# A change to a kernel

A Trainium2 kernel in raw Bass. Each change is traced through the code before it is run; then its result is given, and at the end why.

## The inputs

From the reference program:

~~~python
kernel_name = 'mk_adaln_d2_jaxref_r8_ace0a3'
~~~

The reference program's inputs, by name, type and shape:

~~~text
L0_attn_x: float32 [1, 1024, 512]
L0_attn_A_log: float32 [512, 16]
L0_attn_D: float32 [512]
L0_attn_x_proj_w: float32 [48, 512]
L0_attn_dt_proj_w: float32 [512, 16]
L0_attn_dt_proj_b: float32 [512]
L0_ffn_base_W: float32 [512, 512]
L0_ffn_base_b: float32 [512]
L0_ffn_router_W: float32 [15, 512]
L0_ffn_router_b: float32 [15]
L0_ffn_A: float32 [8, 16, 512]
L0_ffn_B: float32 [8, 512, 16]
L0_ffn_expert_map: int32 [15]
L0_c: float32 [1, 512]
L0_wmod: float32 [512, 3072]
L1_attn_w_attn: float32 [512, 1536]
L1_attn_b_attn: float32 [1536]
L1_attn_w_proj: float32 [512, 512]
L1_attn_b_proj: float32 [512]
L1_ffn_w_gate: float32 [1376, 512]
L1_ffn_w_up: float32 [1376, 512]
L1_ffn_w_down: float32 [512, 1376]
L1_c: float32 [1, 512]
L1_wmod: float32 [512, 3072]
~~~

## The kernel

This version passes the check below. Parts that the changes do not touch are left out, as marked.

~~~python
import math
from contextlib import ExitStack
import numpy as np
import concourse.bass as bass
from concourse import mybir
SQRT_HALF = 0.5 ** 0.5
P = 128
T, D = 1024, 512
NT, DC = T // P, D // P
HALF = 512
NS, RANK = 16, 16
E, R, NR = 8, 16, 15
NH, HD = 32, 16
GH = 4
NG = NH // GH
INTER = 1376
IC = (INTER + P - 1) // P
EPS = 1e-5
MAGIC = 12582912.0
LOW = -3e38
ATT_K = 96
ATT_R = 3
ATT_A = 24
ATT_S = ATT_K + ATT_A
ATT_ALL = ATT_S + ATT_R
PARTS_Q = (0, 0, 1, 1, 0, 2)
PARTS_K = (0, 1, 0, 1, 2, 0)
# ... lines 28 to 31 left out
ALU = mybir.AluOpType
ACT = mybir.ActivationFunctionType
AX = mybir.AxisListType.X
UNITS = (
# ... lines 36 to 41 left out
UNIT_COLS = (1024, 1024, 1024, 1024, 512)
UNIT_AT = (0, 1024, 2048, 3072, 4096)
NU = len(UNITS)
FU = NU * GH
SPIECES = tuple((i, k0, min(512, (i + 1) * P - k0)) for i in range(NT) for k0 in (0, 512) if k0 < (i + 1) * P)
NP1 = len(SPIECES)
NPG = NP1 * GH
S_FROM, S_STEP, R_AT = 0, 3, 17
def program(nc, a, out):
    ctx = ExitStack()
    with ctx:
        KB = 1024
        base = 16512
        def at(name, kb, shape, dt=F32, off=0):
            return nc.alloc_sbuf_tensor_at(name, shape, dt, offset=base + int(kb * KB) + off)
        x_tok = at("x_tok", 0, [P, NT, D])
# ... lines 58 to 62 left out
        def tiny(name, shape, dt=F32):
            n = int(np.prod(shape[1:])) * (2 if dt == BF16 else 4)
            t = nc.alloc_sbuf_tensor_at(name, shape, dt, offset=base + small[0])
            small[0] += (n + 31) // 32 * 32
            assert small[0] <= 30 * KB
            return t
# ... lines 69 to 88 left out
        F_AT, H_AT, WP_AT, G_AT = 32, 80, 96, 104
# ... lines 90 to 92 left out
        OT = at("OT", F_AT + 43, [P, T])
        hT = at("hT", H_AT, [P, DC, T])
        AO = at("AO", H_AT, [P, NT, D])
# ... lines 96 to 104 left out
        RG = G_AT + 72
        sp_log = at("sp_log", RG, [P, DC, HALF])
        sp_exp = at("sp_exp", RG + 8, [P, DC, HALF])
        sp_w = at("sp_w", RG + 16, [P, DC, HALF])
        dA = at("dA", RG, [P, DC, HALF])
        dBx = at("dBx", RG + 8, [P, DC, HALF])
        hs = at("hs", RG + 16, [P, 2, HALF])
        hC = at("hC", RG + 20, [P, 2, HALF])
        B_sb = at("B_sb", RG + 24, [P, 2, HALF])
        dtin = at("dtin", WP_AT, [RANK, T])
        BCs = at("BCs", WP_AT + 4, [96, T], BF16)
        zb = at("zb", WP_AT + 6, [P, HALF], BF16)
        mid = at("mid", WP_AT + 7, [2 * NS, HALF], BF16)
        lgt = at("lgt", RG, [P, NT, NR])
        prb = at("prb", RG + 1, [P, NT, NR])
# ... lines 120 to 131 left out
        hwT = at("hwT", G_AT + 44, [P, T])
        yst = at("yst", G_AT + 48, [P, 2, D])
        bbc = at("bbc", G_AT + 52, [P, D])
        qkf = at("qkf", G_AT + 40, [P, 2, HALF])
        qkp = at("qkp", G_AT + 44, [P, 3, 3, HALF], BF16)
        vbc = at("vbc", G_AT + 54, [P, D])
        V = at("V", G_AT + 68, [P, NT, D])
        prob = at("prob", G_AT, [P, 4608])
        stack = at("stack", G_AT + 20, [P, 2, 2, GH, T], BF16)
        negm = at("negm", G_AT + 52, [P, P], BF16)
        Vp = at("Vp", G_AT + 84, [P, 2, NT, GH, 32])
        mrow = at("mrow", G_AT + 92, [P, 2, GH, NT])
        rr = at("rr", G_AT + 92, [P, GH * NT], off=256)
        rd = at("rd", G_AT + 92, [GH * NT, P], off=512)
        r3 = at("r3", G_AT + 93, [GH * NT, 3, P], BF16)
        rec = at("rec", G_AT + 94, [P, 2, 4, GH])
        AOT = at("AOT", G_AT, [P, DC, T])
        bpc = at("bpc", G_AT + 66, [P, D])
        wd = at("wd", G_AT + 24, [P, IC, D])
        inter = at("inter", G_AT + 56, [P, IC, T])
        f_e = at("f_e", G_AT, [P, 2, HALF])
        f_r = at("f_r", G_AT + 4, [P, 2, HALF])
        f_y = at("f_y", G_AT + 8, [P, 2, HALF])
        f_s = at("f_s", G_AT + 12, [P, 2, HALF])
        f_m = at("f_m", G_AT + 16, [P, 2, HALF])
        f_a = at("f_a", G_AT + 20, [P, 2, HALF])
        ps = ctx.enter_context(nc.psum_tensor("ps", [P, 8, HALF], F32))
        parts_dram = nc.dram_tensor("parts_dram", (3, 2 * D, T), BF16, kind="Internal").ap()
        sems = {}
        def sem(name):
            if name not in sems:
                sems[name] = ctx.enter_context(nc.semaphore(name))
            return sems[name]
        for n in ("in_c in_x in_id in_misc in_l0 in_lf in_attn in_proj in_gu in_down in_att "
                  "c_exp c_silu mod_acc mod_mm mod_done negA setup "
                  "ln_ve ln_rstd ln_norm ln_tr ln_hT "
                  "xp_mm xp_dt xp_bc dt_mm sp_e sp_w sp_act sp_lo sp_dve sp_free "
                  "b_mm c_mm b_evac da_done dbx_done scan_done st_done hc_done sum_done y_done ym yt "
                  "x0 ar_mm r_soft r_exp hw_done hw_tr hw_evac f0_mm f0_y x1 x1pre bias0 "
                  "qk_mm qk_evac qk_split v_mm v_done "
                  "s_mm m_done rr_max r_part rec_done r_rdy rt_mm rt_evac st_mm exp_done pv_done ot_evac ot_tr ao_done vp_rdy vp_init "
                  "aot_tr aot_evac pj_mm pj_y x2 x2pre bias1 "
                  "g_mm f_exp f_sgn f_y0 f_out dn_mm dn_y0 dn_sgn dn_y dn_done out_dma dchain pchain achain").split():
            sem(n)
        in_wm = [[sem(f"in_wm{l}{k}") for k in range(DC)] for l in range(2)]
        qk_wr = [sem(f"qk_wr{i}") for i in range(3)]
        stk = [[sem(f"stk{i}{a_}") for a_ in range(2)] for i in range(2)]
        rrow = [sem(f"rrow{i}") for i in range(2)]
        S = sems
        block = ctx.enter_context(nc.Block())
        def half(h):
            return slice(h * HALF, (h + 1) * HALF)
        def tile(t):
            return slice(t * P, (t + 1) * P)
        def groups(eng, body):
            body(0, 0, False)
            body(1, 1, False)
            with eng.Fori(1, NG // 2 - 1) as m:
                body(m * 2, 0, False)
                body(m * 2 + 1, 1, False)
            body(NG - 2, 0, False)
            body(NG - 1, 1, True)
        def first(g):
            return isinstance(g, int) and g == 0
        def scan_turns(eng, body):
            for h in range(2):
                body(h, 0, h == 0, False)
                with eng.Fori(1, NS // 2 - 1) as m:
                    body(h, m, False, False)
                body(h, NS // 2 - 1, False, True)
        def M_of(i):
            return min(P, INTER - (i % IC) * P)
        def sign(act, i, M):
            act.wait_ge(S["f_y0"], i + 1)
            if i >= 2:
                act.wait_ge(S["f_out"], i - 1)
            act.activation(f_s[0:M, i % 2, :], f_y[0:M, i % 2, :], ACT.Sign, scale=-1.0).then_inc(S["f_sgn"], 1)
        @block.sync
        def _(sp):
            def load(dst, src, s):
                sp.dma_start(dst, src).then_inc(s, 16)
            load(cc[:], a["c"], S["in_c"])
            load(x_tok[:], a["x"], S["in_x"])
            load(identf[:], a["ident"], S["in_id"])
            for k in range(DC):
                load(wmod[:, k, :], a["wmod0"][k * P:(k + 1) * P, :], in_wm[0][k])
            misc = [(sel[:].bitcast(U16), a["sel"]), (nA[:], a["A_log"]), (dtb[:], a["dt_b"]), (Dp[:], a["D"]),
                    (bqk[:], a["b_qk"]), (identb[:].bitcast(U16), a["identb"])]
            for dst, src in misc:
                load(dst, src, S["in_misc"])
            load(xpw[:], a["xpw"].rearrange("(k p) n -> p k n", p=P), S["in_l0"])
            load(dtw[:], a["dtw"], S["in_l0"])
            load(wbase[:], a["wbase"].rearrange("(k p) n -> p k n", p=P), S["in_lf"])
            load(war[:], a["war"].rearrange("(k p) n -> p k n", p=P), S["in_lf"])
            load(wlb[:], a["wlb"], S["in_lf"])
            load(wattn[:], a["wattn"].rearrange("(k p) n -> p k n", p=P), S["in_attn"])
            sp.wait_ge(S["mod_mm"], 1)
            for k in range(DC):
                load(wmod[:, k, :], a["wmod1"][k * P:(k + 1) * P, :], in_wm[1][k])
            sp.wait_ge(S["x0"], NT)
            for dst, src in ((lower[:], a["lower"]), (eidx[:], a["eidx"]), (emapi[:], a["emap"].partition_broadcast(P)),
                             (rb[:], a["router_b"].partition_broadcast(P)), (bbc[:], a["base_b"].partition_broadcast(P))):
                load(dst, src, S["bias0"])
            sp.wait_ge(S["mod_mm"], 2)
            load(wg[:], a["wg"].rearrange("(k p) n -> p k n", p=P), S["in_gu"])
            load(wu[:], a["wu"].rearrange("(k p) n -> p k n", p=P), S["in_gu"])
            load(wproj[:], a["wproj"].rearrange("(k p) n -> p k n", p=P), S["in_proj"])
            sp.wait_ge(S["x1"], NT)
            load(vbc[:], a["b_v"].partition_broadcast(P), S["bias1"])
            load(bpc[:], a["b_proj"].partition_broadcast(P), S["bias1"])
            for i in range(16):
                sp.wait_ge(S["qk_split"], i + 1)
                ob, h = i // 2, i % 2
                for part in range(3):
                    sp.dma_start(parts_dram[part, ob * P:(ob + 1) * P, half(h)], qkp[:, i % 3, part, :]) \
                      .then_inc(qk_wr[i % 3], 16)
            for i in range(3):
                sp.wait_ge(qk_wr[i], 16 * 3 * len(range(i, 16, 3)))
            sp.wait_ge(S["v_done"], NT)
            sp.wait_ge(S["qk_evac"], 16)
            load(negm[:].bitcast(U16), a["negm"], S["in_att"])
            for s in range(2):
                for j in range(GH):
                    load(stack[ATT_K:ATT_S, s, 0, j, :].bitcast(U16), a["qconst"], S["in_att"])
                    load(stack[ATT_S:ATT_ALL, s, 1, j, :].bitcast(U16), a["kones"], S["in_att"])
            def load_stack(g, s, a_):
                pair = slice(2 * a_, 2 * a_ + 2)
                for o, order in ((0, PARTS_Q), (1, PARTS_K)):
                    for b, part in enumerate(order):
                        src = parts_dram[part, bass.ds(g * (GH * HD) + (o * D + a_ * 2 * HD), 2 * HD), :]
                        load(stack[16 * b:16 * b + 16, s, o, pair, :],
                             src.rearrange("(h d) t -> d h t", d=HD), stk[s][a_])
                load(stack[ATT_K:ATT_S, s, 1, pair, :].bitcast(U16),
                     a["alibi"][bass.ds(g * GH + 2 * a_, 2), :, :].rearrange("h r t -> r h t"), stk[s][a_])
            def load_shift(g, s):
                sp.wait_ge(S["rt_evac"], g + 1)
                for r in range(3):
                    load(stack[ATT_S + r:ATT_S + r + 1, s, 0, :, :]
                         .rearrange("o h (i c) -> o (h i) c", c=P), r3[:, r, :], rrow[s])
# ... lines 271 to 274 left out
            def attention(g, s, last):
                if last:
                    return
                if not (isinstance(g, int) and g == 0):
                    sp.wait_ge(S["st_mm"], g * FU)
                load_stack(g + 1, 1 - s, 1)
                if not (isinstance(g, int) and g + 2 >= NG):
                    sp.wait_ge(S["st_mm"], g * FU + FU // 2)
                    load_stack(g + 2, s, 0)
                load_shift(g + 1, 1 - s)
# ... lines 285 to 289 left out
            for t in range(NT):
                sp.wait_ge(S["dn_done"], t + 1)
                sp.dma_start(out[tile(t), :], x_tok[:, t, :]).then_inc(S["out_dma"], 16)
            sp.wait_ge(S["out_dma"], 16 * NT)
        @block.gpsimd
        def _(pool):
            n = [0]
            def link(ins):
                n[0] += 1
                ins.then_inc(S["pchain"], 1)
                pool.wait_ge(S["pchain"], n[0])
# ... lines 301 to 304 left out
            def ln_rstd(l, h):
                pool.wait_ge(S["ln_ve"], 2 * l + h + 1)
                pool.tensor_tensor(rstd[:, 4 * h:4 * h + 4], veps[:, 4 * h:4 * h + 4], mhalf[:, 0:4], ALU.pow) \
                    .then_inc(S["ln_rstd"], 1)
            def pre_add(l, s, row):
                for t in range(NT):
                    pool.wait_ge(S["ln_norm"], NT * l + t + 1)
                    pool.tensor_tensor(x_tok[:, t, :], x_tok[:, t, :], row, ALU.add).then_inc(S[s], 1)
            def add_out(sy, sx, spre):
                for t in range(NT):
                    pool.wait_ge(S[sy], t + 1)
                    pool.wait_ge(S[spre], t + 1)
                    pool.tensor_tensor(x_tok[:, t, :], x_tok[:, t, :], yst[:, t % 2, :], ALU.add) \
                        .then_inc(S[sx], 1)
            ln_rstd(0, 0)
            ln_rstd(0, 1)
            for i in range(2 * DC):
                h, c = i // DC, i % DC
                if c == 0:
                    for c_ in range(DC):
                        pool.wait_ge(S["sp_e"], DC * h + c_ + 1)
                        pool.tensor_tensor(uT[:, c_, half(h)], sp_exp[:, c_, :], uT[:, c_, half(h)], ALU.subtract) \
                            .then_inc(S["sp_lo"], 1)
                pool.wait_ge(S["sp_dve"], i + 1)
                link(pool.tensor_tensor(dtT[:, c, half(h)], dtT[:, c, half(h)], sp_log[:, c, :], ALU.add))
                pool.tensor_tensor(uT[:, c, half(h)], dtT[:, c, half(h)], hT[:, c, half(h)], ALU.mult) \
                    .then_inc(S["sp_free"], 1)
            pool.wait_ge(S["sp_free"], 2 * DC)
            def scan(h, m, first_, last):
                for o in range(2):
                    N = m * 2 + (16 * h + o)
                    pool.wait_ge(S["b_evac"], N + 1)
                    for c in range(DC):
                        if not (first_ and o == 0):
                            pool.wait_ge(S["scan_done"], N * DC + (c - 3))
                        pool.tensor_tensor(dBx[:, c, :], uT[:, c, half(h)], B_sb[:, o, :], ALU.mult) \
                            .then_inc(S["dbx_done"], 1)
# ... lines 342 to 351 left out
            pool.wait_ge(S["v_done"], NT)
            link(pool.memset(Vp[:, :, :, :, HD:32], 0.0))
            link(pool.memset(Vp[:, :, :, :, HD:HD + 1], 1.0))
            pool.wait_ge(S["in_att"], 16 * (1 + 2 * 2 * GH))
            pool.wait_ge(S["in_misc"], 16 * 6)
            def values(g, s):
                if not (isinstance(g, int) and g < 2):
                    pool.wait_ge(S["pv_done"], g * FU - FU)
                pool.tensor_copy(Vp[:, s, :, :, 0:HD],
                                 V[:, :, bass.ds(g * (GH * HD), GH * HD)]
                                 .rearrange("p t (h d) -> p t h d", d=HD)).then_inc(S["vp_rdy"], 1)
            values(0, 0)
            def attention(g, s, last):
                if last:
                    return
                values(g + 1, 1 - s)
            groups(pool, attention)
            add_out("pj_y", "x2", "x2pre")
            ln_rstd(3, 0)
            ln_rstd(3, 1)
        @block.scalar
        def _(act):
            n = [0]
            def link(ins):
                n[0] += 1
                ins.then_inc(S["achain"], 1)
                act.wait_ge(S["achain"], n[0])
            A_ = act.activation
            act.wait_ge(S["in_c"], 16)
            A_(ce[:], cc[:], ACT.Exp, scale=-1.0).then_inc(S["c_exp"], 1)
            def ln_out(l, layer, jshift, jscale):
                for h in range(2):
                    act.wait_ge(S["ln_tr"], NT * l + 4 * h + 4)
                    if h == 0:
                        act.wait_ge(S["mod_done"], layer + 1)
                    for c in range(DC):
                        A_(hT[:, c, half(h)], ps[:, 4 * h + c, :], ACT.Identity,
                           scale=modc[:, layer, jscale, c:c + 1], bias=modc[:, layer, jshift, c:c + 1]) \
                            .then_inc(S["ln_hT"], 1)
            act.wait_ge(S["in_misc"], 16 * 6)
            A_(nA[:], nA[:], ACT.Exp).then_inc(S["negA"], 1)
            ln_out(0, 0, 0, 1)
            for h in range(2):
                for c in range(DC):
                    i = DC * h + c
                    act.wait_ge(S["dt_mm"], i + 1)
                    if h:
                        act.wait_ge(S["sp_free"], c + 1)
                    link(A_(sp_log[:, c, :], ps[:, 4 * h + c, :], ACT.Abs, bias=dtb[:, c:c + 1]))
                    link(A_(sp_exp[:, c, :], sp_log[:, c, :], ACT.Exp, scale=-1.0))
                    A_(uT[:, c, half(h)], sp_exp[:, c, :], ACT.Square, scale=SQRT_HALF).then_inc(S["sp_e"], 1)
                for c in range(DC):
                    act.wait_ge(S["sp_w"], DC * h + c + 1)
                    A_(sp_log[:, c, :], sp_w[:, c, :], ACT.Ln).then_inc(S["sp_act"], 1)
            act.wait_ge(S["sp_free"], 2 * DC)
            act.wait_ge(S["negA"], 2)
            def scan(h, m, first_, last):
                for o in range(2):
                    N = m * 2 + (16 * h + o)
                    act.wait_ge(S["b_mm"], N + 1)
                    if not first_:
                        act.wait_ge(S["dbx_done"], N * DC - 4)
                    A_(B_sb[:, o, :], ps[:, 6 + o, :], ACT.Copy).then_inc(S["b_evac"], 1)
                    for c in range(DC):
                        if not (first_ and o == 0):
                            act.wait_ge(S["scan_done"], N * DC + (c - 3))
                        A_(dA[:, c, :], dtT[:, c, half(h)], ACT.Exp,
                           scale=nA[:, bass.ds(m * 2 + (o + c * NS), 1)]).then_inc(S["da_done"], 1)
            scan_turns(act, scan)
            ln_out(1, 0, 3, 4)
            act.wait_ge(S["r_soft"], 1)
            A_(prb[:], lgt[:], ACT.Exp).then_inc(S["r_exp"], 1)
            for b in range(2):
                act.wait_ge(S["hw_tr"], 4 * b + 4)
                A_(hwT[:, half(b)], ps[:, b, :], ACT.Copy).then_inc(S["hw_evac"], 1)
            ln_out(2, 1, 0, 1)
            for i in range(16):
                act.wait_ge(S["qk_mm"], i + 1)
                if i >= 2:
                    act.wait_ge(S["qk_split"], i - 1)
                A_(qkf[:, i % 2, :], ps[:, i % 4, :], ACT.Identity, bias=bqk[:, i // 2:i // 2 + 1],
                   scale=1.0 / HD if i < 8 else 1.0).then_inc(S["qk_evac"], 1)
            def attention(g, s, last):
                for f in range(FU):
                    u = f % NU
                    act.wait_ge(S["st_mm"], g * FU + (f + 1))
                    if not (first(g) and f < NU):
                        act.wait_ge(S["pv_done"], g * FU + (f - NU + 1))
                    b0 = 2 + 2 * (f % 2)
                    nb = UNIT_COLS[u] // HALF
                    A_(prob[:, UNIT_AT[u]:UNIT_AT[u] + UNIT_COLS[u]].rearrange("p (b c) -> p b c", b=nb),
                       ps[:, b0:b0 + nb, :], ACT.Exp).then_inc(S["exp_done"], 1)
                act.wait_ge(S["pv_done"], g * FU + FU)
                if not first(g):
                    act.wait_ge(S["ot_tr"], g * 2)
                for b in range(2):
                    A_(OT[:, half(b)], ps[:, 6 + b, :], ACT.Copy).then_inc(S["ot_evac"], 1)
            groups(act, attention)
            for h in range(2):
                act.wait_ge(S["aot_tr"], 4 * h + 4)
                for c in range(DC):
                    A_(AOT[:, c, half(h)], ps[:, 4 * h + c, :], ACT.Copy).then_inc(S["aot_evac"], 1)
            ln_out(3, 1, 3, 4)
            for i in range(2 * IC):
                ib, s = i % IC, i % 2
                M = min(P, INTER - ib * P)
                act.wait_ge(S["g_mm"], i + 1)
                if i >= 2:
                    act.wait_ge(S["f_y0"], i - 1)
                A_(f_e[0:M, s, :], ps[0:M, 2 * s, :], ACT.Exp, scale=-1.0).then_inc(S["f_exp"], 1)
                if i >= 1:
                    sign(act, i - 1, M_of(i - 1))
            sign(act, 2 * IC - 1, M_of(2 * IC - 1))
            for t in range(NT):
                act.wait_ge(S["dn_y0"], t + 1)
                if t >= 2:
                    act.wait_ge(S["dn_y"], t - 1)
                A_(f_s[:, t % 2, :], f_y[:, t % 2, :], ACT.Sign, scale=-1.0).then_inc(S["dn_sgn"], 1)
        @block.tensor
        def _(pe):
            mm = pe.matmul
            def ln_transpose(l, h):
                for t in range(4 * h, 4 * h + 4):
                    pe.wait_ge(S["ln_norm"], NT * l + t + 1)
                    for c in range(DC):
                        ins = pe.transpose(ps[:, 4 * h + c, (t % 4) * P:(t % 4 + 1) * P],
                                           xn[:, t % 2, c * P:(c + 1) * P], identf[:])
                    ins.then_inc(S["ln_tr"], 1)
            def modulations(layer, cols, rows, bank):
                pe.wait_ge(S["mod_acc"], layer + 1)
                for j in cols:
                    for c in range(DC):
                        mm(ps[:, bank, j * DC + c:j * DC + c + 1], wmod[:, 0, j * D + c * P:j * D + (c + 1) * P],
                           ones[:, 0:1], start=True, stop=True)
                for r, j in enumerate(rows):
                    ins = mm(ps[:, bank + 1 + r, :], ones[:], wmod[:, 0, j * D:(j + 1) * D], start=True, stop=True)
                ins.then_inc(S["mod_mm"], 1)
            pe.wait_ge(S["in_id"], 16)
            pe.wait_ge(S["setup"], 3)
            ln_transpose(0, 0)
            modulations(0, (0, 1, 2, 3, 4), (5,), 6)
            pe.wait_ge(S["mod_done"], 1)
            ln_transpose(0, 1)
            pe.wait_ge(S["in_l0"], 32)
            for h in range(2):
                pe.wait_ge(S["ln_hT"], 4 * h + 4)
                for k in range(DC):
                    ins = mm(ps[0:64, 4 * h, :], xpw[:, k, :], hT[:, k, half(h)], start=(k == 0), stop=(k == DC - 1))
                ins.then_inc(S["xp_mm"], 1)
                pe.wait_ge(S["xp_dt"], h + 1)
                for c in range(DC):
                    mm(ps[:, 4 * h + c, :], dtw[:, c * P:(c + 1) * P], dtin[:, half(h)], start=True, stop=True) \
                        .then_inc(S["dt_mm"], 1)
            def broadcast(h, n, o, guarded):
                N = n + 16 * h
                if guarded:
                    pe.wait_ge(S["b_evac"], N - 1)
                mm(ps[:, 6 + o, :], sel[:, bass.ds(n, 1)].to_broadcast([96, P]), BCs[:, half(h)],
                   start=True, stop=True).then_inc(S["b_mm"], 1)
                if guarded:
                    pe.wait_ge(S["hc_done"], N * DC - 4)
                mm(ps[:, 4 + o, :], sel[:, bass.ds(n + NS, 1)].to_broadcast([96, P]), BCs[:, half(h)],
                   start=True, stop=True).then_inc(S["c_mm"], 1)
            def scan(h, m, first_, last):
                if isinstance(m, int) and m == 0:
                    if h == 0:
                        pe.wait_ge(S["in_misc"], 16 * 6)
                        pe.wait_ge(S["xp_bc"], 2)
                        pe.wait_ge(S["sp_dve"], 2 * DC)
# ... lines 521 to 527 left out
                for o in range(2):
                    N = m * 2 + (16 * h + o)
# ... lines 530 to 548 left out
            ln_transpose(1, 1)
            pe.wait_ge(S["in_lf"], 48)
            pe.wait_ge(S["ln_hT"], 16)
            for t in range(NT):
# ... lines 553 to 556 left out
            def base_out(t):
                for k in range(DC):
                    mm(ps[:, 4 + t % 4, :], hT[:, k, tile(t)], wbase[:, k, :], start=(k == 0), stop=False)
            def lora_out(t):
                mm(ps[:, 4 + t % 4, :], hwT[:, tile(t)], wlb[:], start=False, stop=True).then_inc(S["f0_mm"], 1)
            for t in range(4):
                base_out(t)
# ... lines 564 to 578 left out
            ln_transpose(2, 1)
            pe.wait_ge(S["in_attn"], 16)
            pe.wait_ge(S["ln_hT"], 24)
            for i in range(16):
# ... lines 583 to 595 left out
            def shift_transpose(g):
                pe.wait_ge(S["r_rdy"], g + 1)
                pe.transpose(ps[0:GH * NT, 0, 0:P], rr[:], identf[:]).then_inc(S["rt_mm"], 1)
            def stack_waits(s, g, n):
                return (g - s) * (8 * n) + 16 * n
            pe.wait_ge(S["qk_evac"], 16)
            pe.wait_ge(S["v_done"], NT)
            pe.wait_ge(S["in_att"], 16 * (1 + 2 * 2 * GH))
            def scores(g, s, p):
                j, (i, k0, w) = p // NP1, SPIECES[p % NP1]
# ... lines 606 to 619 left out
            def transposed_scores(g, s, f):
# ... lines 621 to 632 left out
                ins.then_inc(S["st_mm"], 1)
            def weighted_values(g, s, f, beside=None):
                j, u = f // NU, f % NU
                if f == 0:
# ... lines 637 to 651 left out
            def attention(g, s, last):
                for f in range(FU):
# ... lines 654 to 662 left out
                    if ahead:
                        if S_STEP > 3 and len(UNITS[(f - 2) % NU]) != 2:
                            scores(g + 1, 1 - s, p + 2)
                        scores(g + 1, 1 - s, p + S_STEP - 1)
                    if not last and f == R_AT:
                        shift_transpose(g + 1)
                weighted_values(g, s, FU - 2)
                weighted_values(g, s, FU - 1)
                for b in range(2):
# ... lines 672 to 678 left out
                    for t in range(4):
                        ins = pe.transpose(ps[:, 1 - b, tile(t)], OT[:, (4 * b + t) * P:(4 * b + t + 1) * P], identf[:])
                    ins.then_inc(S["ot_tr"], 1)
            groups(pe, attention)
            pe.wait_ge(S["ao_done"], 2 * NG)
            for h in range(2):
                for t in range(4 * h, 4 * h + 4):
# ... lines 686 to 688 left out
                    ins.then_inc(S["aot_tr"], 1)
            pe.wait_ge(S["in_proj"], 16)
            for t in range(NT):
                pe.wait_ge(S["aot_evac"], 4 if t < 4 else 8)
                if t >= 4:
                    pe.wait_ge(S["pj_y"], t - 3)
                for k in range(DC):
                    ins = mm(ps[:, t % 4, :], AOT[:, k, tile(t)], wproj[:, k, :], start=(k == 0), stop=(k == DC - 1))
                ins.then_inc(S["pj_mm"], 1)
            pe.wait_ge(S["x2"], NT)
            ln_transpose(3, 0)
            ln_transpose(3, 1)
            pe.wait_ge(S["in_gu"], 32)
            for i in range(2 * IC):
                h, ib, s = i // IC, i % IC, i % 2
                M = M_of(i)
                pe.wait_ge(S["ln_hT"], 28 + 4 * h)
                if i >= 2:
                    pe.wait_ge(S["f_y0"], i - 1)
                for b, w in ((0, wg), (1, wu)):
                    for k in range(DC):
                        ins = mm(ps[0:M, 2 * s + b, :], w[:, k, ib * P:ib * P + M], hT[:, k, half(h)],
                                 start=(k == 0), stop=(k == DC - 1))
                ins.then_inc(S["g_mm"], 1)
            pe.wait_ge(S["in_down"], 32)
            for t in range(NT):
                pe.wait_ge(S["f_out"], IC * (t // 4 + 1))
                if t >= 4:
                    pe.wait_ge(S["dn_y"], t - 3)
                for k in range(IC):
                    M = M_of(k)
                    ins = mm(ps[:, 4 + t % 4, :], inter[0:M, k, tile(t)], wd[0:M, k, :],
                             start=(k == 0), stop=(k == IC - 1))
                ins.then_inc(S["dn_mm"], 1)
        @block.vector
        def _(v):
            n = [0]
            def link(ins):
                n[0] += 1
                ins.then_inc(S["dchain"], 1)
                v.wait_ge(S["dchain"], n[0])
            ts, tt, stt = v.tensor_scalar, v.tensor_tensor, v.scalar_tensor_tensor
            def ln_norm(l, h):
                for t in range(4 * h, 4 * h + 4):
                    v.bn_stats(stats[:, t, :], x_tok[:, t, :]).then_inc(S["dchain"], 1)
                    n[0] += 1
                v.wait_ge(S["dchain"], n[0])
                for t in range(4 * h, 4 * h + 4):
                    v.bn_aggr(mv[:, t, :], stats[:, t, :]).then_inc(S["dchain"], 1)
                    n[0] += 1
                v.wait_ge(S["dchain"], n[0])
                ts(veps[:, 4 * h:4 * h + 4], mv[:, 4 * h:4 * h + 4, 1], EPS, None, ALU.add).then_inc(S["ln_ve"], 1)
                v.wait_ge(S["ln_rstd"], 2 * l + h + 1)
                for t in range(4 * h, 4 * h + 4):
                    if not (l == 0 and t < 2):
                        v.wait_ge(S["ln_tr"], NT * l + t - 1)
                    ts(xn[:, t % 2, :], x_tok[:, t, :], mv[:, t, 0:1], rstd[:, t:t + 1], ALU.subtract, ALU.mult) \
                        .then_inc(S["ln_norm"], 1)
            def mod_sum(layer):
                v.wait_ge(in_wm[layer][0], 16)
                link(ts(wmod[:, 0, :], wmod[:, 0, :], sc[:, layer, 0:1], None, ALU.mult))
                for k in range(1, DC):
                    v.wait_ge(in_wm[layer][k], 16)
                    ins = stt(wmod[:, 0, :], wmod[:, k, :], sc[:, layer, k:k + 1], wmod[:, 0, :], ALU.mult, ALU.add)
                    if k < DC - 1:
                        link(ins)
                ins.then_inc(S["mod_acc"], 1)
            def gate(dst, src, tmp):
                link(ts(tmp, src, 0.0, 2.0, ALU.is_ge, ALU.mult))
                link(stt(dst, tmp, 1.0, src, ALU.subtract, ALU.mult))
                link(ts(dst, dst, 0.25, None, ALU.max))
                link(stt(dst, tmp, 1.0, dst, ALU.subtract, ALU.mult))
            v.wait_ge(S["in_c"], 16)
            v.wait_ge(S["c_exp"], 1)
            link(ts(ce[:], ce[:], 1.0, None, ALU.add))
            link(v.reciprocal(ce[:], ce[:]))
            link(tt(sc[:], cc[:], ce[:], ALU.mult))
            v.wait_ge(S["in_x"], 16)
            ln_norm(0, 0)
            mod_sum(0)
# ... lines 769 to 775 left out
            link(ts(bqk[:, 0:4], bqk[:, 0:4], 1.0 / HD, None, ALU.mult))
            ts(nA[:], nA[:], -1.0, None, ALU.mult).then_inc(S["negA"], 1)
            ts(modc[:, 0, 4, :], modc[:, 0, 4, :], 1.0, None, ALU.add).then_inc(S["mod_done"], 1)
            ln_norm(0, 1)
            v.wait_ge(S["in_misc"], 16 * 6)
            bcf = wrk[0:32, :]
            for h in range(2):
# ... lines 783 to 793 left out
                for c in range(DC):
                    v.wait_ge(S["sp_e"], DC * h + c + 1)
                    ts(sp_w[:, c, :], sp_exp[:, c, :], 1.0, None, ALU.add).then_inc(S["sp_w"], 1)
                for c in range(DC):
                    ts(dtT[:, c, half(h)], ps[:, 4 * h + c, :], dtb[:, c:c + 1], 0.0, ALU.add, ALU.max)
# ... lines 799 to 806 left out
            def scan(h, m, first_, last):
                def contribution(o, c):
                    N = m * 2 + (16 * h + o)
                    v.wait_ge(S["scan_done"], N * DC + (c + 1))
                    if h == 0:
                        v.tensor_copy(state[:, bass.ds(m * 2 + (o + c * NS), 1)], hs[:, c % 2, HALF - 1:HALF]) \
                            .then_inc(S["st_done"], 1)
                    v.wait_ge(S["c_mm"], N + 1)
                    if not (first_ and o == 0 and c < 2):
                        v.wait_ge(S["sum_done"], N * DC + (c - 1))
                    tt(hC[:, c % 2, :], hs[:, c % 2, :], ps[:, 4 + o, :], ALU.mult).then_inc(S["hc_done"], 1)
                before = None
                for o in range(2):
                    N = m * 2 + (16 * h + o)
# ... lines 821 to 832 left out
                if last:
# ... lines 834 to 838 left out
                    for t in range(4):
                        v.wait_ge(S["yt"], 4 * h + t + 1)
                        tt(x_tok[:, 4 * h + t, :], x_tok[:, 4 * h + t, :], ps[:, t, :], ALU.add).then_inc(S["x0"], 1)
                    if h == 0:
                        v.wait_ge(S["st_done"], DC * NS)
# ... lines 844 to 857 left out
            link(v.reduce_max(mx, lgt[:], AX))
            tt(lgt[:], lgt[:], mx.unsqueeze(2).to_broadcast([P, NT, NR]), ALU.subtract).then_inc(S["r_soft"], 1)
            v.wait_ge(S["r_exp"], 1)
            link(v.reduce_sum(sm, prb[:], AX))
# ... lines 862 to 892 left out
            def gated(mmsem, ysem, xsem, bank, g):
                for t in range(NT):
                    v.wait_ge(S[mmsem], t + 1)
                    if t >= 2:
                        v.wait_ge(S[xsem], t - 1)
                    tt(yst[:, t % 2, :], ps[:, bank + t % 4, :], g[:], ALU.mult).then_inc(S[ysem], 1)
# ... lines 899 to 907 left out
            link(ts(modc[:, 1, 4, :], modc[:, 1, 4, :], 1.0, 1.0 / 128.0, ALU.add, ALU.mult))
            ts(modc[:, 1, 3, :], modc[:, 1, 3, :], 1.0 / 128.0, None, ALU.mult).then_inc(S["mod_done"], 1)
            v.wait_ge(S["x1"], NT)
            ln_norm(2, 0)
# ... lines 912 to 914 left out
            for i in range(16):
# ... lines 916 to 921 left out
                link(v.tensor_copy(qkp[:, s3, 1, :], qkf[:, s, :]))
                tt(qkp[:, s3, 2, :], qkf[:, s, :], qkp[:, s3, 1, :], ALU.subtract).then_inc(S["qk_split"], 1)
            for t in range(NT):
                v.wait_ge(S["v_mm"], t + 1)
                tt(V[:, t, :], ps[:, 4 + t % 4, :], vbc[:], ALU.add).then_inc(S["v_done"], 1)
            v.wait_ge(S["v_done"], NT)
            v.wait_ge(qk_wr[0], 48 * 6)
# ... lines 929 to 931 left out
            def maxima(g, s):
# ... lines 933 to 938 left out
                if not first(g):
                    v.wait_ge(S["rt_mm"], g)
                tt(rr[:], flat_m[:, 0, :], flat_m[:, 1, :], ALU.max).then_inc(S["rr_max"], 1)
                v.wait_ge(S["rr_max"], g + 1)
                ts(rr[:], rr[:], -1.0, None, ALU.mult) \
                    .then_inc(S["r_rdy"], 1)
                v.wait_ge(S["rt_mm"], g + 1)
# ... lines 946 to 949 left out
                v.wait_ge(S["r_part"], g * 3 + 1)
                tt(rd[:], pr, r3[:, 0, :], ALU.subtract).then_inc(S["r_part"], 1)
                v.wait_ge(S["r_part"], g * 3 + 2)
                v.tensor_copy(r3[:, 1, :], rd[:]).then_inc(S["r_part"], 1)
                v.wait_ge(S["r_part"], g * 3 + 3)
                tt(r3[:, 2, :], rd[:], r3[:, 1, :], ALU.subtract).then_inc(S["rt_evac"], 1)
            maxima(0, 0)
            def attention(g, s, last):
                if not last:
                    maxima(g + 1, 1 - s)
                for b in range(2):
                    v.wait_ge(S["ot_tr"], g * 2 + (b + 1))
                    o = ps[:, 1 - b, :].rearrange("p (t j d) -> p t j d", t=4, d=32)
                    v.reciprocal(rec[:, b, :, :], o[:, :, :, HD]).then_inc(S["rec_done"], 1)
                    v.wait_ge(S["rec_done"], g * 2 + (b + 1))
                    tt(AO[:, 4 * b:4 * b + 4, bass.ds(g * (GH * HD), GH * HD)].rearrange("p t (j d) -> p t j d", d=HD),
                       o[:, :, :, 0:HD], rec[:, b, :, :].unsqueeze(3).to_broadcast([P, 4, GH, HD]), ALU.mult) \
                        .then_inc(S["ao_done"], 1)
            groups(v, attention)
            gated("pj_mm", "pj_y", "x2", 0, ga1)
            v.wait_ge(S["x2"], NT)
            ln_norm(3, 0)
            ln_norm(3, 1)
            def trunc(y, s, M, sgn_sem, sgn_count, dst, dst_scale=None):
                link(ts(f_a[0:M, s, :].bitcast(I32), y.bitcast(I32), 0x7FFFFFFF, None, ALU.bitwise_and))
                link(ts(f_m[0:M, s, :], f_a[0:M, s, :], MAGIC, None, ALU.add))
                link(stt(f_a[0:M, s, :], f_m[0:M, s, :], MAGIC, f_a[0:M, s, :], ALU.subtract, ALU.subtract))
                link(stt(f_m[0:M, s, :], f_a[0:M, s, :], 0.0, f_m[0:M, s, :], ALU.is_gt, ALU.subtract))
                v.wait_ge(sgn_sem, sgn_count)
                return stt(dst, f_m[0:M, s, :], MAGIC, f_s[0:M, s, :], ALU.add, ALU.mult)
            for i in range(2 * IC):
                h, ib, s = i // IC, i % IC, i % 2
                M = M_of(i)
                v.wait_ge(S["f_exp"], i + 1)
                link(ts(f_r[0:M, s, :], f_e[0:M, s, :], 1.0, None, ALU.add))
                link(v.reciprocal(f_r[0:M, s, :], f_r[0:M, s, :]))
                link(stt(f_r[0:M, s, :], ps[0:M, 2 * s, :], 128.0, f_r[0:M, s, :], ALU.mult, ALU.mult))
                if i >= 2:
                    v.wait_ge(S["f_sgn"], i - 1)
                link(tt(f_y[0:M, s, :], f_r[0:M, s, :], ps[0:M, 2 * s + 1, :], ALU.mult))
                ts(f_y[0:M, s, :], f_y[0:M, s, :], -128.0, 127.0, ALU.max, ALU.min).then_inc(S["f_y0"], 1)
                v.wait_ge(S["f_y0"], i + 1)
                trunc(f_y[0:M, s, :], s, M, S["f_sgn"], i + 1, inter[0:M, ib, half(h)]).then_inc(S["f_out"], 1)
            for t in range(NT):
                s = t % 2
                v.wait_ge(S["dn_mm"], t + 1)
                link(ts(f_y[:, s, :], ps[:, 4 + t % 4, :], 128.0, -128.0, ALU.mult, ALU.max))
                ts(f_y[:, s, :], f_y[:, s, :], 127.0, None, ALU.min).then_inc(S["dn_y0"], 1)
                v.wait_ge(S["dn_y0"], t + 1)
                link(trunc(f_y[:, s, :], s, P, S["dn_sgn"], t + 1, f_r[:, s, :]))
                tt(f_r[:, s, :], f_r[:, s, :], gb1[:], ALU.mult).then_inc(S["dn_y"], 1)
                v.wait_ge(S["dn_y"], t + 1)
                tt(x_tok[:, t, :], x_tok[:, t, :], f_r[:, s, :], ALU.add).then_inc(S["dn_done"], 1)
def bf16_bits(x):
    b = np.ascontiguousarray(x, dtype=np.float32).view(np.uint32)
    return ((b + 0x7FFF + ((b >> 16) & 1)) >> 16).astype(np.uint16)
def bf16_value(b):
    return (b.astype(np.uint32) << 16).view(np.float32)
def alibi_slopes():
    cp2 = 2 ** math.floor(math.log2(NH))
    b = 2 ** (-2 ** (-(math.log2(cp2) - 3)))
    return (b ** np.arange(1, cp2 + 1, dtype=np.float32)).astype(np.float32)
def constants():
    def three(x):
        h = bf16_bits(x)
        m = bf16_bits(x - bf16_value(h))
        return h, m, bf16_bits(x - bf16_value(h) - bf16_value(m))
    sl = alibi_slopes()
    p = np.arange(P)
    j = np.arange(T)
    qconst = np.zeros((ATT_A, T), np.float32)
    alibi = np.zeros((NH, ATT_A, T), np.uint16)
    for b in range(NT):
        qconst[3 * b:3 * b + 3, b * P:(b + 1) * P] = 1.0
        for n, part in enumerate(three(sl[:, None] * (j - (b * P + 64)).astype(np.float32)[None, :])):
            alibi[:, 3 * b + n, :] = part
    return {
        "ident": np.eye(P, dtype=np.float32), "identb": bf16_bits(np.eye(P)),
        "sel": bf16_bits(np.tile(np.eye(2 * NS), (3, 1))),
        "negm": bf16_bits(np.where(p[:, None] > p[None, :], -1e38, 0.0)),
        "qconst": bf16_bits(qconst), "kones": bf16_bits(np.ones((ATT_R, T))), "alibi": alibi,
        "lower": np.tile(np.tril(np.ones((NR, NR), np.float32), -1)[None], (P, 1, 1)),
        "eidx": np.tile(np.arange(E, dtype=np.float32)[None, :, None], (P, 1, NR)),
    }
def kernel(**inp):
# ... lines 1035 to 1044 left out
    arrays = dict(
# ... lines 1046 to 1049 left out
        D=cols(g["L0_attn_D"]), dt_b=cols(g["L0_attn_dt_proj_b"]),
# ... lines 1051 to 1061 left out
    aps = {k: nc.dram_tensor(f"in_{k}", x.shape, mybir.dt.from_np(x.dtype), kind="ExternalInput").ap()
           for k, x in arrays.items()}
    out = nc.dram_tensor("out_x", (T, D), F32, kind="ExternalOutput").ap()
# ... lines 1065 to 1068 left out
~~~

## The check

Each version is built for the chip and then run in the instruction-level simulator with its race detector on. The run must end, and the outputs must be finite and agree with the reference within bounds. A version can fail by a data race, a semaphore race, a deadlock, NaN or inf, wrong values, a read of memory that it has not written, or a refusal by the build. The simulator fills memory that was never written with NaN and refuses most reads of bytes that still belong to an earlier tile.

## Change 1, to the kernel above

~~~diff
--- before.py
+++ after.py
@@ -147,14 +147,15 @@
         rec = at("rec", G_AT + 94, [P, 2, 4, GH])
         AOT = at("AOT", G_AT, [P, DC, T])
         bpc = at("bpc", G_AT + 66, [P, D])
-        wd = at("wd", G_AT + 24, [P, IC, D])
-        inter = at("inter", G_AT + 56, [P, IC, T])
         f_e = at("f_e", G_AT, [P, 2, HALF])
         f_r = at("f_r", G_AT + 4, [P, 2, HALF])
         f_y = at("f_y", G_AT + 8, [P, 2, HALF])
         f_s = at("f_s", G_AT + 12, [P, 2, HALF])
-        f_m = at("f_m", G_AT + 16, [P, 2, HALF])
-        f_a = at("f_a", G_AT + 20, [P, 2, HALF])
+        f_a = at("f_a", G_AT + 16, [P, 2, HALF])
+        f_m = at("f_m", G_AT + 20, [P, 2, HALF])
+        wd = at("wd", G_AT + 24, [P, IC, D])
+        inter = at("inter", G_AT + 46, [P, IC, T], BF16)
+        wdp = at("wdp", G_AT + 68, [P, 3, IC, D], BF16)
         ps = ctx.enter_context(nc.psum_tensor("ps", [P, 8, HALF], F32))
         parts_dram = nc.dram_tensor("parts_dram", (3, 2 * D, T), BF16, kind="Internal").ap()
         sems = {}
@@ -162,7 +163,7 @@
             if name not in sems:
                 sems[name] = ctx.enter_context(nc.semaphore(name))
             return sems[name]
-        for n in ("in_c in_x in_id in_misc in_l0 in_lf in_attn in_proj in_gu in_down in_att "
+        for n in ("in_c in_x in_id in_misc in_l0 in_lf in_attn in_proj in_gu in_down wd_p0 wd_p1 wd_p2 wd_r0 wd_r1 in_att "
                   "c_exp c_silu mod_acc mod_mm mod_done negA setup "
                   "ln_ve ln_rstd ln_norm ln_tr ln_hT "
                   "xp_mm xp_dt xp_bc dt_mm sp_e sp_w sp_act sp_lo sp_dve sp_free "
@@ -201,11 +202,6 @@
                 body(h, NS // 2 - 1, False, True)
         def M_of(i):
             return min(P, INTER - (i % IC) * P)
-        def sign(act, i, M):
-            act.wait_ge(S["f_y0"], i + 1)
-            if i >= 2:
-                act.wait_ge(S["f_out"], i - 1)
-            act.activation(f_s[0:M, i % 2, :], f_y[0:M, i % 2, :], ACT.Sign, scale=-1.0).then_inc(S["f_sgn"], 1)
         @block.sync
         def _(sp):
             def load(dst, src, s):
@@ -369,6 +365,13 @@
             add_out("pj_y", "x2", "x2pre")
             ln_rstd(3, 0)
             ln_rstd(3, 1)
+            for i in range(IC + 1):
+                for part, k in ((0, i), (1, i - 1)):
+                    if 0 <= k < IC:
+                        M = M_of(k)
+                        pool.wait_ge(S[f"wd_p{part}"], k + 1)
+                        pool.tensor_tensor(wd[0:M, k, :], wd[0:M, k, :], wdp[0:M, part, k, :], ALU.subtract) \
+                            .then_inc(S[f"wd_r{part}"], 1)
         @block.scalar
         def _(act):
             n = [0]
@@ -455,18 +458,29 @@
             for i in range(2 * IC):
                 ib, s = i % IC, i % 2
                 M = min(P, INTER - ib * P)
+                for part in range(3):
+                    k = i - part
+                    if 0 <= k < IC:
+                        if part == 0 and k == 0:
+                            act.wait_ge(S["in_down"], 32)
+                        if part:
+                            act.wait_ge(S[f"wd_r{part - 1}"], k + 1)
+                        A_(wdp[0:M_of(k), part, k, :], wd[0:M_of(k), k, :], ACT.Copy).then_inc(S[f"wd_p{part}"], 1)
                 act.wait_ge(S["g_mm"], i + 1)
                 if i >= 2:
                     act.wait_ge(S["f_y0"], i - 1)
-                A_(f_e[0:M, s, :], ps[0:M, 2 * s, :], ACT.Exp, scale=-1.0).then_inc(S["f_exp"], 1)
-                if i >= 1:
-                    sign(act, i - 1, M_of(i - 1))
-            sign(act, 2 * IC - 1, M_of(2 * IC - 1))
+                link(A_(f_e[0:M, s, :], ps[0:M, 2 * s, :], ACT.Exp, scale=-1.0))
+                link(A_(f_e[0:M, s, :], f_e[0:M, s, :], ACT.Ln, bias=1.0))
+                A_(f_e[0:M, s, :], f_e[0:M, s, :], ACT.Exp, scale=-1.0).then_inc(S["f_exp"], 1)
+                act.wait_ge(S["f_y0"], i + 1)
+                if i >= 2:
+                    act.wait_ge(S["f_out"], i - 1)
+                A_(f_s[0:M, s, :], f_y[0:M, s, :], ACT.Sign).then_inc(S["f_sgn"], 1)
             for t in range(NT):
                 act.wait_ge(S["dn_y0"], t + 1)
                 if t >= 2:
                     act.wait_ge(S["dn_y"], t - 1)
-                A_(f_s[:, t % 2, :], f_y[:, t % 2, :], ACT.Sign, scale=-1.0).then_inc(S["dn_sgn"], 1)
+                A_(f_s[:, t % 2, :], f_y[:, t % 2, :], ACT.Sign).then_inc(S["dn_sgn"], 1)
         @block.tensor
         def _(pe):
             mm = pe.matmul
@@ -710,15 +724,16 @@
                         ins = mm(ps[0:M, 2 * s + b, :], w[:, k, ib * P:ib * P + M], hT[:, k, half(h)],
                                  start=(k == 0), stop=(k == DC - 1))
                 ins.then_inc(S["g_mm"], 1)
-            pe.wait_ge(S["in_down"], 32)
+            pe.wait_ge(S["wd_p2"], IC)
             for t in range(NT):
                 pe.wait_ge(S["f_out"], IC * (t // 4 + 1))
                 if t >= 4:
                     pe.wait_ge(S["dn_y"], t - 3)
                 for k in range(IC):
                     M = M_of(k)
-                    ins = mm(ps[:, 4 + t % 4, :], inter[0:M, k, tile(t)], wd[0:M, k, :],
-                             start=(k == 0), stop=(k == IC - 1))
+                    for part in range(3):
+                        ins = mm(ps[:, 4 + t % 4, :], inter[0:M, k, tile(t)], wdp[0:M, part, k, :],
+                                 start=(k == 0 and part == 0), stop=(k == IC - 1 and part == 2))
                 ins.then_inc(S["dn_mm"], 1)
         @block.vector
         def _(v):
@@ -970,7 +985,7 @@
             v.wait_ge(S["x2"], NT)
             ln_norm(3, 0)
             ln_norm(3, 1)
-            def trunc(y, s, M, sgn_sem, sgn_count, dst, dst_scale=None):
+            def trunc(y, s, M, sgn_sem, sgn_count, dst):
                 link(ts(f_a[0:M, s, :].bitcast(I32), y.bitcast(I32), 0x7FFFFFFF, None, ALU.bitwise_and))
                 link(ts(f_m[0:M, s, :], f_a[0:M, s, :], MAGIC, None, ALU.add))
                 link(stt(f_a[0:M, s, :], f_m[0:M, s, :], MAGIC, f_a[0:M, s, :], ALU.subtract, ALU.subtract))
@@ -981,9 +996,7 @@
                 h, ib, s = i // IC, i % IC, i % 2
                 M = M_of(i)
                 v.wait_ge(S["f_exp"], i + 1)
-                link(ts(f_r[0:M, s, :], f_e[0:M, s, :], 1.0, None, ALU.add))
-                link(v.reciprocal(f_r[0:M, s, :], f_r[0:M, s, :]))
-                link(stt(f_r[0:M, s, :], ps[0:M, 2 * s, :], 128.0, f_r[0:M, s, :], ALU.mult, ALU.mult))
+                link(stt(f_r[0:M, s, :], ps[0:M, 2 * s, :], 128.0, f_e[0:M, s, :], ALU.mult, ALU.mult))
                 if i >= 2:
                     v.wait_ge(S["f_sgn"], i - 1)
                 link(tt(f_y[0:M, s, :], f_r[0:M, s, :], ps[0:M, 2 * s + 1, :], ALU.mult))
@@ -993,13 +1006,13 @@
             for t in range(NT):
                 s = t % 2
                 v.wait_ge(S["dn_mm"], t + 1)
-                link(ts(f_y[:, s, :], ps[:, 4 + t % 4, :], 128.0, -128.0, ALU.mult, ALU.max))
+                link(ts(f_y[:, s, :], ps[:, 4 + t % 4, :], -128.0, -128.0, ALU.mult, ALU.max))
                 ts(f_y[:, s, :], f_y[:, s, :], 127.0, None, ALU.min).then_inc(S["dn_y0"], 1)
                 v.wait_ge(S["dn_y0"], t + 1)
                 link(trunc(f_y[:, s, :], s, P, S["dn_sgn"], t + 1, f_r[:, s, :]))
                 tt(f_r[:, s, :], f_r[:, s, :], gb1[:], ALU.mult).then_inc(S["dn_y"], 1)
                 v.wait_ge(S["dn_y"], t + 1)
-                tt(x_tok[:, t, :], x_tok[:, t, :], f_r[:, s, :], ALU.add).then_inc(S["dn_done"], 1)
+                tt(x_tok[:, t, :], x_tok[:, t, :], f_r[:, s, :], ALU.subtract).then_inc(S["dn_done"], 1)
 def bf16_bits(x):
     b = np.ascontiguousarray(x, dtype=np.float32).view(np.uint32)
     return ((b + 0x7FFF + ((b >> 16) & 1)) >> 16).astype(np.uint16)
~~~

### Trace

1. Hunks, in order.
 - Layout: `wd` stays at G_AT+24. `inter` moves from +56 to +46 and becomes BF16. `wdp` [P,3,IC,D] BF16 is new at +68. `f_a` and `f_m` swap offsets +16 and +20.
 - Semaphores: `wd_p0..2`, `wd_r0..1` are added. `sign` is removed.
 - Pool: a tail loop subtracts `wdp` parts from `wd` in place.
 - Scalar: copies from `wd` to `wdp`; Exp, Ln(bias=1.0), Exp on `f_e`; Sign in the same trip, without scale=-1; Sign likewise in the down stage.
 - Tensor: waits `wd_p2` instead of `in_down`; three BF16 matmuls per k in banks 4 to 7.
 - Vector: `trunc` loses an unused argument; the reciprocal goes; factor -128.0; final subtract.

2. Space. `wd` is 11·512·4 = 22528 B, 22 KiB: +24..46. `inter` is 11·1024·2 = 22528 B: +46..68. `wdp` is 3·11·512·2 = 33792 B, 33 KiB: +68..101. The end is 16512 + (104+101)·1024 = 226432 B, below 229376 B (224 KiB) per partition. The six f_ buffers of 4 KiB fill 0..24. The new tensors do not overlap one another. Kilobyte 100..101 is newly used; the old `inter` and `B_sb` both ended at +100. Some placements are in left-out lines and are not guessed at.

3. Does `inter` at +46..68 hit live data? `yst` is at 48..52, `bpc` at 66..68, `stack` at 20..52, `vbc` at 54..56. The first `inter` write is in Vector trip 0, after `v.wait_ge(S["x2"], NT)`. Pool's `add_out("pj_y", "x2", "x2pre")` reads `yst` and increments `x2` itself, after waiting `x2pre` for every t, so a `bpc` add counted by x2pre is finished as well. `stack` readers are matmuls issued before the projection, and TensorE completes matmuls in program order; Vector waited `pj_mm`. `vbc` is covered by `v.wait_ge(S["v_done"], NT)`.

4. Does `wdp` at +68..101 hit live data, now that ScalarE is the writer? It covers `V`, `Vp`, `mrow`, `rr`, `rd`, `r3`, `rec`. ScalarE arrives after `ln_out(3, ...)`, which waited `ln_tr` 32; those transposes follow `pe.wait_ge(S["x2"], NT)` and `pe.wait_ge(S["ao_done"], 2 * NG)`. The last `rec` read increments `ao_done`. The last `V` read increments `vp_rdy`, whose consumer is inside `weighted_values`, partly left out; `Vp` reads are matmuls preceding `pj_mm`. The last `rd` and `r3` engine reads precede `rt_evac`, which SP awaits in `load_shift`; the matching `rrow` wait is in left-out PE lines. `attention`, `scores` and `maxima` are also partly left out, and the verdict does not lean on them further.

5. The split chain, by hand.
 - ScalarE trip 0: waits `in_down` 32, copies part 0 of k=0, wd_p0=1. Pool trip 0: waits wd_p0≥1, `wd[0]` -= `wdp[0]`, wd_r0=1.
 - ScalarE trip 1: part 0 of k=1, then wd_r0≥1, part 1 of k=0, wd_p1=1. Pool trip 1: wd_p0≥2, subtract k=1; wd_p1≥1, subtract part 1 of k=0, wd_r1=1.
 - Trip 2: part 2 of k=0 waits wd_r1≥1, supplied by Pool trip 1.
 - Middle, trip 6: part 1, k=5 waits wd_r0≥6 (Pool trip 5); part 2, k=4 waits wd_r1≥5 (Pool trip 5).
 - End: Pool trip 11 does part 1 of k=10, and wd_r1 reaches 11. ScalarE trip 12 copies part 2 of k=10, so wd_p2=11=IC, within its 22 trips.
 No cycle is present. The issuing line of the `wd` load is left out, but it still counts on `in_down`, and `wd` kept its address.

6. Is Pool's second access to `wd[k]` ordered, given that consecutive Pool instructions do not synchronise the Q7 cores? The first subtract raises wd_r0 to k+1, ScalarE waits for it and raises wd_p1, and Pool waits for that. A semaphore path separates them. The in-place write also waits for ScalarE's read through wd_p0. For k=10 every access uses M=96, so no unloaded row is touched by the added code.

7. Legality. Pool's operands are all SBUF, fp32 and bf16 in, fp32 out. The ScalarE copy is fp32 in, bf16 out, both SBUF. `bias=1.0` is an immediate where printed calls used `[P,1]` biases; the Trainium skill's ScalarE page lists immediates for scale and bias. The new matmul has bf16 on both sides. The semaphore list remains under the 256 on the core, of which some are reserved.

8. Handshake of the gate loop. ScalarE trip i: `f_exp` becomes i+1, then it waits `f_y0` i+1. Vector trip i waits `f_exp` i+1 and `f_sgn` i-1, the latter met by ScalarE's trip i-2, then raises `f_y0`. ScalarE then waits `f_out` i-1, from Vector trip i-2, and raises `f_sgn`; Vector's `trunc` waits for i+1. Trip 0, trip 2 (f_out≥1, f_sgn≥1) and trip 21 (f_out≥20, f_sgn≥20) all proceed. PE trip i waits only `f_y0` i-1. The earlier Sign therefore costs overlap, not progress.

9. Reuse of `f_e[s]` and banks. ScalarE rewrites `f_e[s]` after `f_y0` i-1, which follows Vector's linked read in trip i-2. The first two activations are linked, so the in-place chain is ordered. Vector reads bank 2s only after `f_exp`, thus after ScalarE's bank read; PE rewrites it after `f_y0`. No same-bank overlap appears.

10. Values. exp(-ln(1+e^-g)) equals 1/(1+e^-g); large positive g gives ln 1 = 0 and then 1. `trunc` computes gt - m + MAGIC = -trunc|y|; times sign(y) this is -trunc(y), where formerly sign(-y) gave +trunc(y). The down sum is negated, `-128.0` restores its sign before max -128 and min 127. The second `trunc` negates again, and `ALU.subtract` adds the right amount to `x_tok`. The signs close.

11. Does BF16 lose anything? `inter` holds integers of magnitude at most 128, exact in eight significant bits. `wdp` holds high, middle and low parts, together 24 bits, so the fp32 weight is carried. Start falls on k=0, part 0 and stop on k=10, part 2: one group per bank. Rounding at truncation boundaries can move, through the Ln/Exp sigmoid; a rare one-step flip is possible.

12. Down stage waits. PE waits wd_p2≥11, so all parts 2 are written; parts 0 and 1 come earlier through the chain. `inter` is guarded by `f_out` 11 and 22. `f_s` reuse keeps `dn_y` t-1.

13. Weighing. No certain fault is found. The riskiest new access is Pool's in-place rewrite of `wd[k]` between ScalarE copies, closed by `pool.wait_ge(S[f"wd_p{part}"], k + 1)` with `act.wait_ge(S[f"wd_r{part - 1}"], k + 1)`. Residual risks are the flips of step 11 and the builder's handling of `bias=1.0`. The forecast is a pass.

Verdict before the run: it passes the check (chance of passing: 83 in 100).

### Result

The version passed the check.

## Why change 1 passed

A near version deadlocked:

~~~text
DeadlockException: Deadlock detected!
simulate(): machine quiescent with 52 timeline(s) still parked — deadlock:
  core 0 I-1005: parked on SemWait { wait: SyncWait { sync_type: semaphore, id: 110, ant_name: Some("wd_p0"), wait_mode: sem_ge_imm, wait_value: Some(1), wait_reg: None }, receive_overhead_ns: 35 }
  core 0 I-1989: parked on SemWait { wait: SyncWait { sync_type: semaphore, id: 126, ant_name: Some("ln_tr"), wait_mode: sem_ge_imm, wait_value: Some(28), wait_reg: None }, receive_overhead_ns: 4 }
[cut]
~~~

From that version to this one:

~~~diff
--- before.py
+++ after.py
@@ -364,4 +364,6 @@
             groups(pool, attention)
             add_out("pj_y", "x2", "x2pre")
+            ln_rstd(3, 0)
+            ln_rstd(3, 1)
             for i in range(IC + 1):
                 for part, k in ((0, i), (1, i - 1)):
@@ -371,6 +373,4 @@
                         pool.tensor_tensor(wd[0:M, k, :], wd[0:M, k, :], wdp[0:M, part, k, :], ALU.subtract) \
                             .then_inc(S[f"wd_r{part}"], 1)
-            ln_rstd(3, 0)
-            ln_rstd(3, 1)
         @block.scalar
         def _(act):
~~~

The easiest break lay in where Pool's new `wd` loop stands relative to its two `ln_rstd(3, ...)` calls. Pool runs its stream in program order, and the loop opens with a wait for `wd_p0` at 1. ScalarE raises that only after `ln_out(3, 1, 3, 4)`, whose first wait is `ln_tr` at NT·3+4 = 28. PE's `ln_transpose(3, 0)` needs `ln_norm`, and Vector's `ln_norm(3, 0)` waits for `ln_rstd` at 2·3+0+1 = 7, which only Pool supplies.

The passing version issues `ln_rstd(3, 0)` and `ln_rstd(3, 1)` before `for i in range(IC + 1):`. Each waits only for `ln_ve` (7, then 8), which Vector raises without needing anything from the loop.

The near version differs only in placing both calls after the loop. Its message shows I-1005 parked on `wd_p0` at 1, matching Pool's first loop wait, and I-1989 on `ln_tr` at 28, matching ScalarE's. The Vector and PE waits between them are not in the printed part of the message, so those links come from the code.

The deciding rule comes from the code: a wait at the head of an in-order stream withholds every later increment of that stream. Once past `ln_rstd`, the loop runs against ScalarE without a cycle, as the wait counts show.

The trace in hindsight. The forecast was right, and step 5's counts of the split chain hold. But "No cycle is present" was tested only inside that chain: no step traced `wd_p0` back through `ln_tr` and `ln_norm` to Pool's `ln_rstd`, the path on which the near version hung. Step 13 therefore named a lesser risk.

Step 8 is false in "PE trip i waits only `f_y0` i-1": PE also waits for `ln_hT` at 28 + 4·h, so 28 and then 32, and for `f_y0` only from i = 2.

Steps 2, 4 and 5 touched left-out lines and said so. The result settles, for the checker, the doubts about `bias=1.0`, the rounding flips of step 11 and those unseen placements; it does not settle them for the chip.

To carry over. When a loop with cross-engine waits is added to one engine's stream, trace its first wait back through every producer and confirm that any increment they need from that same engine is issued before that wait.
